# A change to a kernel

A Trainium2 kernel in Tile. Each change is traced through the code before it is run; then its result is given, and at the end why.

## The reference

~~~python
import numpy as np
import jax
import jax.numpy as jnp
def _softmax(x, axis=-1):
    return jax.nn.softmax(x, axis=axis)
def _gelu(x):
    return jax.nn.gelu(x, approximate=True)
def _silu(x):
    return jax.nn.silu(x)
def _sigmoid(x):
    return jax.nn.sigmoid(x)
def _layernorm(x, axis=-1, eps=1e-5):
    m = jnp.mean(x, axis=axis, keepdims=True)
    v = jnp.var(x, axis=axis, keepdims=True)
    return (x - m) / jnp.sqrt(v + eps)
def _scatter_add(tgt, idx, src, axis=0):
    return tgt.at[idx].add(src)
def _segment_sum(src, seg, n):
    return jax.ops.segment_sum(src, seg, n)
kernel_name = 'mk_adj_seq_d1_adj_256_870abe'
def setup_inputs(seed: int = 0):
    np.random.seed(seed)
    _w = jnp.asarray
    def _rec_inputs():
        import jax
        import jax.numpy as jnp
        _gk = jax.random.key(seed)
        x = -9.806e-05 + 1 * jax.random.normal(jax.random.fold_in(_gk, 1), (16, 1024, 256), jnp.float32)
        _a = jax.random.bernoulli(jax.random.fold_in(_gk, 2), 0.00390625, (1024, 1024))
        _a = jnp.logical_or(_a, jnp.swapaxes(_a, -1, -2))
        _a = jnp.logical_or(_a, jnp.eye(1024, dtype=bool))
        _af = _a.astype(jnp.float32)
        _af = _af * jax.random.uniform(jax.random.fold_in(_gk, 3), (1024, 1024), jnp.float32, 0.05, 0.189921)
        adj = _af
        return x, adj
    x, adj = _rec_inputs()
    def _L0_gnn_setup():
        import jax, jax.numpy as jnp
        import numpy as np
        B, C, D = (16, 128, 256)
        key = jax.random.key(seed)
        ks = jax.random.split(key, 12)
        s = 0.05
        return {'h_t': jax.random.normal(ks[0], (B, C, D), jnp.float32), 'A_a': jax.random.normal(ks[1], (C, C), jnp.float32) * s, 'A_m': jax.random.normal(ks[2], (C, C), jnp.float32) * s, 'W1': jax.random.normal(ks[3], (2 * D, D), jnp.float32) * s, 'b1': jax.random.normal(ks[4], (D,), jnp.float32) * s, 'W2': jax.random.normal(ks[5], (D, 1), jnp.float32) * s, 'b2': jax.random.normal(ks[6], (1,), jnp.float32) * s, 'Wa': jax.random.normal(ks[7], (D, D), jnp.float32) * s, 'ba': jax.random.normal(ks[8], (D,), jnp.float32) * s, 'Wm': jax.random.normal(ks[9], (D, D), jnp.float32) * s, 'bm': jax.random.normal(ks[10], (D,), jnp.float32) * s, 'beta1': jnp.float32(1.0), 'beta2': jnp.float32(1.0), 'beta3': jnp.float32(1.0)}
    _L0_gnn_all = _L0_gnn_setup()
    _L0_gnn_in = {k: v for k, v in _L0_gnn_all.items() if k in ('W1', 'b1', 'W2', 'b2', 'Wa', 'ba', 'Wm', 'bm', 'beta1', 'beta2', 'beta3', )}
    del _L0_gnn_all
    return {
        "x": x,
        "adj": adj,
        "L0_gnn_W1": _L0_gnn_in["W1"],
        "L0_gnn_b1": _L0_gnn_in["b1"],
        "L0_gnn_W2": _L0_gnn_in["W2"],
        "L0_gnn_b2": _L0_gnn_in["b2"],
        "L0_gnn_Wa": _L0_gnn_in["Wa"],
        "L0_gnn_ba": _L0_gnn_in["ba"],
        "L0_gnn_Wm": _L0_gnn_in["Wm"],
        "L0_gnn_bm": _L0_gnn_in["bm"],
        "L0_gnn_beta1": _L0_gnn_in["beta1"],
        "L0_gnn_beta2": _L0_gnn_in["beta2"],
        "L0_gnn_beta3": _L0_gnn_in["beta3"],
    }
def reference(x, adj, L0_gnn_W1, L0_gnn_b1, L0_gnn_W2, L0_gnn_b2, L0_gnn_Wa, L0_gnn_ba, L0_gnn_Wm, L0_gnn_bm, L0_gnn_beta1, L0_gnn_beta2, L0_gnn_beta3):
    import jax
    import jax.numpy as jnp
    def _L0_gnn_ref(h_t, A_a, A_m, W1, b1, W2, b2, Wa, ba, Wm, bm, beta1, beta2, beta3):
        import jax, jax.numpy as jnp
        import numpy as np
        B, C, D = (16, 128, 256)
        d = h_t.shape[-1]
        pre_u = jnp.einsum('bud,dk->buk', h_t, W1[:d])
        pre_v = jnp.einsum('bvd,dk->bvk', h_t, W1[d:])
        hidden = jax.nn.relu(pre_u[:, :, None, :] + pre_v[:, None, :, :] + b1)
        S = jax.nn.sigmoid(jnp.einsum('buvk,ko->buvo', hidden, W2)[..., 0] + b2[0])
        a_t = jnp.einsum('buv,bud->bvd', S * A_a, h_t)
        m_t = jnp.einsum('uv,bud->bvd', A_m, h_t) * h_t
        z_t = beta1 * h_t + beta2 * (jnp.einsum('bvd,de->bve', a_t, Wa) + ba) + beta3 * (jnp.einsum('bvd,de->bve', m_t, Wm) + bm)
        return z_t
    x = _L0_gnn_ref(x, adj, adj, L0_gnn_W1, L0_gnn_b1, L0_gnn_W2, L0_gnn_b2, L0_gnn_Wa, L0_gnn_ba, L0_gnn_Wm, L0_gnn_bm, L0_gnn_beta1, L0_gnn_beta2, L0_gnn_beta3)
    return x
~~~

## The kernel

This version passes the check below. Parts that the changes do not touch are left out, as marked.

~~~python
from contextlib import ExitStack
import concourse.bass as bass
import concourse.tile as tile
from concourse import bass_isa, mybir
from concourse._compat import with_exitstack
FP = mybir.dt.float32
FR = mybir.dt.float32r
I32 = mybir.dt.int32
AF = mybir.ActivationFunctionType
ALU = mybir.AluOpType
AX = mybir.AxisListType
P = 128
@with_exitstack
def kernel_body(
    ctx: ExitStack,
    tc: tile.TileContext,
    x: bass.AP,
    xT: bass.AP,
    adj: bass.AP,
    adjT: bass.AP,
    W1: bass.AP,
    b1: bass.AP,
# ... lines 23 to 32 left out
):
    nc = tc.nc
    B, N, D = x.shape
    NT = N // P
    DC = D // P
    GB = 4
    NG = B // GB
    GD = GB * D
    W = 64
    NW = P // W
    TW = 5
    E = TW * P
    S = 24
    U = W // 2
    Q = 4
    V = W // Q
    QUARTERS = [[0], [0, 1], [1, 2], [2, 3], [3]]
    RC = 5 + S
    BIG = float(N * N)
    assert D == 256 and DC == 2 and NW == 2 and S % 8 == 0 and TW == Q + 1
    const = ctx.enter_context(tc.tile_pool(name="const", bufs=1))
    dram = ctx.enter_context(tc.tile_pool(name="dram", bufs=1, space=bass.MemoryType.DRAM))
    table = [dram.tile([N, 2 * GD], FP, name=f"table{g}") for g in range(NG)]
    adj_flat = adjT.rearrange("v (u one) -> (v u) one", one=1)
    x_rows = x.rearrange("b n d -> n b d")
    xT_rows = xT.rearrange("b (c p) n -> p (b c) n", p=P)
    def load_rows(src, n, name, engine=nc.scalar):
        t = const.tile([P, n], FP, name=name)
        engine.dma_start(t, bass.AP(tensor=src.tensor, offset=src.offset, ap=[[0, P], [1, n]]))
        return t
    def load_weights(src, name, engine=nc.scalar):
        t = const.tile([P, DC, D], FP, name=name)
        engine.dma_start(t, src.rearrange("(c p) k -> p c k", p=P))
        return t
# ... lines 67 to 70 left out
    b2_b = load_rows(b2, 1, "b2_b")
    def fixed(shape, name, dt=FP):
        return const.tile(shape, dt, name=name)
# ... lines 74 to 91 left out
    MID = TW // 2
# ... lines 93 to 117 left out
    ahead = sums[:, 0].rearrange("p w q v -> p (w q) v")
# ... lines 119 to 122 left out
    def of(q, n=1):
        return hv[:, :, q:q + n, :].to_broadcast([P, NW, n, V])
# ... lines 125 to 139 left out
    nc.vector.tensor_scalar(edge, inw, 0.0, None, ALU.is_equal)
    def spread(parts, v):
        nc.vector.tensor_copy(parts, v)
        nc.vector.tensor_tensor(parts[W:], v[W:], parts[W:].bitcast(FP), ALU.subtract)
        nc.vector.tensor_scalar(parts, parts.bitcast(FP), edge, None, ALU.mult)
    b1_p = fixed([P, D], "b1_p", FR)
    bias_p = fixed([P, D], "bias_p", FR)
    uidx = const.tile([P, NT * NW, TW], I32, name="uidx")
    vidx = const.tile([P, NT * NW, TW], I32, name="vidx")
    val = const.tile([P, NT * NW, TW], FP, name="val")
    onehot = const.tile([P, NT * NW, 2 * Q, V], mybir.dt.bfloat16, name="onehot")
    whose = const.tile([P, NT * NW, E], mybir.dt.uint8, name="whose")
    thr = const.tile([P, NT], FP, name="thr")
    rest = const.tile([P, NT], FP, name="rest")
    nc.gpsimd.memset(val, 0.0)
    turns = const.tile([P, NT + 1], I32, name="turns")
    main = ctx.enter_context(ExitStack())
    gat = main.enter_context(tc.tile_pool(name="gat", bufs=1))
    one = main.enter_context(tc.tile_pool(name="one", bufs=1))
    big = main.enter_context(tc.tile_pool(name="big", bufs=2))
    hts = main.enter_context(tc.tile_pool(name="hts", bufs=NT + 2))
    hta = main.enter_context(tc.tile_pool(name="hta", bufs=2))
    wk = main.enter_context(tc.tile_pool(name="wk", bufs=3))
    psc = main.enter_context(tc.tile_pool(name="psc", bufs=2, space=bass.MemoryType.PSUM))
    psa = main.enter_context(tc.tile_pool(name="psa", bufs=1, space=bass.MemoryType.PSUM))
    psm = main.enter_context(tc.tile_pool(name="psm", bufs=2, space=bass.MemoryType.PSUM))
    def small(name):
        return psm.tile([P, 512], FP, name="misc")
    def aside(vt):
        return psc.tile([P, GD], FP, name="pc") if vt < EARLY - 1 else small("pl")
    NF = 7
    EARLY = 4
    fetched = []
    for i in range(NF):
        fetched.append(gat.tile([P, 2 * GD], FP, name=f"fetched{i}"))
    def lists(vt):
        key = fetched[vt + 1][:, :N] if vt < EARLY else big.tile([P, N], FP, name="key", bufs=1)
        (nc.sync if 2 <= vt < EARLY else nc.gpsimd).dma_start(key, adjT[vt * P:(vt + 1) * P, :])
        yield "load"
        R = wk.tile([P, RC], FP, name="R", bufs=4)
        top = R[:, 5:5 + S]
        count = wk.tile([P, 1], FP, name="count", bufs=4)
        unread = one.tile([P, N], mybir.dt.uint8, name="unread")
        for c in range(0, N, N if vt < EARLY else N // 2):
            c = slice(c, c + (N if vt < EARLY else N // 2))
            nc.vector.scalar_tensor_tensor(key[:, c], key[:, c], 0.0, ukey[:, c], ALU.not_equal, ALU.mult)
            yield "op"
        yield "slot"
        nc.scalar.activation(unread, key, AF.Sign, accum_out=count)
        yield "cut"
        cand = wk.tile([P, N // P, 8], FP, name="cand", bufs=2)
        for c in range(N // P):
            nc.vector.max(cand[:, c, :], key[:, c * P:(c + 1) * P])
            if c < N // P - 1:
                yield "op"
        yield "cut"
        cut = wk.tile([P, 1], FP, name="cut", bufs=2)
        nc.vector.tensor_reduce(cut, cand[:, :, 7], AX.X, ALU.max)
        yield "op"
        keys = cand.rearrange("p c e -> p (c e)")
        nc.vector.scalar_tensor_tensor(keys, keys, cut, keys, ALU.is_ge, ALU.mult)
        yield "op"
        for s in range(0, S, 8):
            nc.vector.max(top[:, s:s + 8], keys)
            yield "op"
            if s + 8 < S:
                nc.vector.scalar_tensor_tensor(keys, keys, top[:, s + 7:s + 8], keys, ALU.is_lt, ALU.mult)
                yield "op"
        used = wk.tile([P, S], FP, name="used", bufs=4)
        nc.vector.tensor_scalar(used, top, 0.0, None, ALU.is_gt, ALU.add, accum_out=R[:, 0:1])
        yield "op"
        nc.vector.tensor_scalar(R[:, 2:3], row, float(N), float(vt * P * N), ALU.mult, ALU.add)
# ... lines 212 to 217 left out
        for i in range(4):
            nc.tensor.matmul(pw[:, i:i + 1], sums[:, i].rearrange("p w q v -> p (w q v)"), R[:, 0:1],
                             start=True, stop=True)
        yield "wait"
        first = R[:, 1:2]
        from_ = wk.tile([P, 1], FP, name="from", bufs=4)
        nc.vector.tensor_scalar(from_, pw[:, 1:2], base, low_, ALU.add, ALU.max)
        yield "op"
        nc.vector.scalar_tensor_tensor(first, from_, high_, pw[:, 0:1], ALU.min, ALU.add)
        yield "op"
        nc.vector.tensor_scalar(from_, pw[:, 2:3], second_, since, ALU.add, ALU.max)
        yield "op"
        nc.vector.tensor_tensor(from_, pw[:, 3:4], from_, ALU.max)
        yield "op"
        held = wk.tile([P, 1], FP, name="held", bufs=4)
        nc.vector.tensor_scalar(held, first, -1.0, until, ALU.mult, ALU.add)
        yield "op"
        nc.vector.tensor_scalar(held, held, 0.0, R[:, 0:1], ALU.max, ALU.min)
        yield "op"
        nc.vector.scalar_tensor_tensor(held, first, from_, held, ALU.is_ge, ALU.mult)
        yield "op"
        nc.vector.tensor_tensor(R[:, 0:1], held, first, ALU.add)
        yield "op"
        nc.vector.tensor_tensor(rest[:, vt:vt + 1], count, held, ALU.subtract)
        yield "cut"
        mark = big.tile([P, E], FP, name="made", bufs=1)
        nc.vector.tensor_scalar(mark, slot, R[:, 0:1], None, ALU.is_lt)
        yield "op"
        none = wk.tile([P, 1], FP, name="none", bufs=4)
        nc.vector.tensor_scalar(none, held, 0.0, float(N + 1), ALU.is_equal, ALU.mult)
        yield "op"
        nc.vector.tensor_scalar(held, held, -1.0, None, ALU.add)
        yield "op"
        nc.vector.scalar_tensor_tensor(mark, slot, first, mark, ALU.is_ge, ALU.mult)
        yield "op"
        last = wk.tile([P, 1], FP, name="last", bufs=4)
        nc.vector.scalar_tensor_tensor(used, nth, held, top, ALU.is_equal, ALU.mult, accum_out=last)
        yield "op"
        nc.vector.tensor_tensor(thr[:, vt:vt + 1], last, none, ALU.add)
        yield "op"
        RR = wk.tile([P, NW, RC], FP, name="RR", bufs=2)
        few = wk.tile([P, E], mybir.dt.uint8, name="few", bufs=2)
        yield "slot"
        nc.scalar.copy(few, mark)
        for w, mine in enumerate((soon, late)):
            nc.vector.tensor_scalar(RR[:, w, :], R, mine, None, ALU.mult)
        yield "step"
        for w in range(NW):
            for h in range(2):
                (nc.gpsimd if vt < EARLY else nc.scalar).dma_start(whose[h * W:(h + 1) * W, vt * NW + w, :], few[w * W:(w + 1) * W])
        pe = aside(vt)
        for j in range(TW):
            nc.tensor.matmul(pe[:, j * NW * RC:(j + 1) * NW * RC], mark[:, j * P:(j + 1) * P],
                             RR.rearrange("p w r -> p (w r)"), start=True, stop=True)
        M = NW * TW
        L = wk.tile([P, M, RC], FP, name="L", bufs=2)
        nc.scalar.copy(L.rearrange("p (w j) r -> p w j r", w=NW),
                       pe[:, :M * RC].rearrange("p (j w r) -> p w j r", w=NW, r=RC))
        yield "wait"
        s_of = wk.tile([P, M], FP, name="s_of", bufs=2)
        nc.vector.tensor_tensor(s_of, slot_of.rearrange("p w j -> p (w j)"), L[:, :, 1], ALU.subtract)
        yield "op"
        eq = wk.tile([P, M, S], FP, name="eq", bufs=1)
        nc.vector.tensor_tensor(eq, nth.unsqueeze(1).to_broadcast([P, M, S]),
                                s_of.unsqueeze(2).to_broadcast([P, M, S]), ALU.is_equal)
        yield "op"
        nc.vector.tensor_tensor(eq, eq, L[:, :, 5:], ALU.mult)
        yield "op"
        k_of = wk.tile([P, M], FP, name="k_of", bufs=2)
        nc.vector.tensor_reduce(k_of, eq, AX.X, ALU.add)
        yield "op"
        sl = slice(vt * NW, (vt + 1) * NW)
        nc.vector.tensor_scalar(uidx[:, sl].rearrange("p w j -> p (w j)"), k_of, -1.0, float(N), ALU.mult, ALU.add)
        yield "op"
        nc.vector.tensor_tensor(k_of, L[:, :, 2], k_of, ALU.subtract)
        yield "op"
        nc.vector.scalar_tensor_tensor(k_of, L[:, :, 3], -BIG, k_of, ALU.mult, ALU.add)
# ... lines 295 to 307 left out
    wanted = []
    def fetch_val(n):
        for i, j in wanted[:n]:
            nc.gpsimd.indirect_dma_start(
                out=val[:, i, j:j + 1], out_offset=None, in_=adj_flat,
                in_offset=bass.IndirectOffsetOnAxis(ap=vidx[:, i, j:j + 1], axis=0),
                bounds_check=N * N - 1, oob_is_err=False)
        del wanted[:n]
    longest = const.tile([P, NT], FP, name="longest")
    def count_rest():
        most = const.tile([P, 1], FP, name="most")
        nc.vector.tensor_reduce(most, longest, AX.X, ALU.max)
        nc.vector.tensor_copy(turns[:, :NT], longest)
        nc.vector.tensor_copy(turns[:, NT:], most)
    due = {}
    def after(step, f):
        due.setdefault(step, []).append(f)
    FIRST = 6
    order = [(g, vt) for some in (range(FIRST), range(FIRST, NT)) for g in range(2) for vt in some]
# ... lines 327 to 330 left out
    def load_hT(k):
        g, nt = k
        hTs[k] = hta.tile([P, GB, DC, P], FP, name="hT_") if k in aside_ else hts.tile([P, GB, DC, P], FP, name="hT")
        nc.sync.dma_start(hTs[k].rearrange("p b c n -> p (b c) n"),
                          xT_rows[:, g * GB * DC:(g + 1) * GB * DC, nt * P:(nt + 1) * P])
    def copy_h(k, engine=nc.scalar):
        g, nt = k
        engine.dma_start(table[g][nt * P:(nt + 1) * P, GD:].rearrange("n (b d) -> n b d", b=GB),
                            x_rows[nt * P:(nt + 1) * P, g * GB:(g + 1) * GB, :])
    def half_product(p, hT, wt, h, begun):
        for bb in range(2):
            for i in range(DC):
                nc.tensor.matmul(p[:, bb * D:(bb + 1) * D], hT[:, 2 * h + bb, i, :], wt[:, i, :],
                                 start=(i == 0 and not begun), stop=(i == DC - 1), skip_group_check=begun)
    def add_row(p, parts):
        nc.tensor.matmul(p, unit, parts.unsqueeze(1).to_broadcast([P, 2, D]),
                         start=True, stop=False, skip_group_check=True)
    def rows(k, tab=None):
        g, nt = k
        tab = big.tile([P, GD], FP, name="tab", bufs=1) if tab is None else tab
        for h in range(2):
            step = yield
            c = slice(2 * h * D, (2 * h + 2) * D)
            p = small("p")
            half_product(p, hTs[k], w_u, h, False)
            nc.scalar.copy(tab[:, c], p)
            if h == 1 and k in again:
                del hTs[k]
        after(step + 1, lambda: nc.sync.dma_start(table[g][nt * P:(nt + 1) * P, :GD], tab))
    cuts = {}
    def halves(k):
        X = cuts[k] = big.tile([P, NW, GD], FR, name="X")
        low = one.tile([P, GD], FP, name="low")
# ... lines 364 to 378 left out
    main.enter_context(tc.manual_schedule(
        engines={engines.PE, engines.DVE, engines.Activation, engines.Pool, engines.SP}))
    def do(step):
        for f in due.pop(step, ()):
            f()
    def go(gen, step):
        try:
            gen.send(step)
        except StopIteration:
            pass
    T = TW * NW
    BS = NG * NT
    def where(n):
        k, s = divmod(n, T)
        w, j = divmod(s, TW)
        return k, *order[k], w, j
    def fetch(n):
        k, g, vt, w, j = where(n)
        nc.gpsimd.indirect_dma_start(
            out=fetched[n % NF], out_offset=None, in_=table[g],
            in_offset=bass.IndirectOffsetOnAxis(ap=uidx[:, vt * NW + w, j:j + 1], axis=0),
            bounds_check=N - 1, oob_is_err=False)
    def whole(pieces):
        return (said for said in pieces if said not in ("op", "slot"))
    made = [whole(lists(vt)) if vt < EARLY else lists(vt) for vt in range(NT)]
    turn = [(g, vt) for g in range(2) for vt in (*range(FIRST, NT), *range(FIRST))]
    tabs = [fetched[0][:, :GD], fetched[NF - 1][:, :GD], *(f[:, GD:] for f in fetched)]
# ... lines 406 to 411 left out
    COPIES = 2
# ... lines 413 to 417 left out
    piece = None
    parts = halves(0)
    for t, turns_ in enumerate(script):
        step = t - 100
# ... lines 422 to 442 left out
    do(len(script) - 100)
    def scale_late():
        nc.vector.tensor_scalar(ba_b, ba_b, be2, None, ALU.mult)
        nc.vector.scalar_tensor_tensor(bias, bias, be3, ba_b, ALU.mult, ALU.add)
        spread(bias_p, bias)
        nc.vector.tensor_scalar(w_a, w_a, be2, None, ALU.mult)
        nc.vector.tensor_scalar(w_m, w_m, be3, None, ALU.mult)
    ts, gates = {}, {}
    marks, pcs, accs, evs, hbs, LTs, lefts = {}, {}, {}, {}, {}, {}, {}
    def load_mark(q):
        marks[q] = big.tile([P, E], FR, name="mark")
        nc.scalar.copy(marks[q], whose[:, order[q // NW][1] * NW + q % NW, :])
    def expand(n):
        k, g, vt, w, j = where(n)
        pcs[n] = psc.tile([P, GD], FP, name="pc")
        for h in range(2):
            c = slice(2 * h * D, (2 * h + 2) * D)
            nc.tensor.matmul(pcs[n][:, c], marks[n // TW][:, j * P:(j + 1) * P], cuts[k][:, w, c],
                             start=True, stop=True)
    def left_adj(n):
        k, g, vt, w, j = where(n)
        i = vt * NW + w
        m = len(QUARTERS[j])
        o = max(2 * j - 1, 0)
        lefts[n] = wk.tile([P, 2, 2 * GB, V], FP, name="left")
        nc.scalar.activation(lefts[n][:, :m, 1::GB, :],
                             onehot[:, i, o:o + m, :].unsqueeze(2).to_broadcast([P, m, GB // 2, V]),
                             AF.Copy, scale=val[:, i, j:j + 1])
    running = []
    def piece_of(r, n):
        said = next(r[0], None)
        if said is None:
            running.remove(r)
        else:
            r[1:] = said not in ("slot", "step"), n + {"load": 4, "wait": 2, "slot": 1, "step": 1}.get(said, 0)
    def fill(n, gap=True):
        for r in running:
            if r[1] == gap and r[2] <= n:
                piece_of(r, n)
                break
    def add(n):
        ts[n] = t = fetched[n % NF][:, :GD]
        nc.vector.tensor_tensor(t, t, pcs.pop(n), ALU.add)
    def gate(n):
        t = ts.pop(n).rearrange("p (b d) -> p b d", b=GB)
        sc = wk.tile([P, GB], FP, name="sc")
        for b in range(GB):
            fill(n)
            nc.vector.scalar_tensor_tensor(t[:, b, :], t[:, b, :], 0.0, w2_b,
                                           ALU.max, ALU.mult, accum_out=sc[:, b:b + 1])
        gates[n] = wk.tile([P, 1, GB, 1], FP, name="gt")
        nc.scalar.activation(gates[n].rearrange("p i b j -> p (i b j)"), sc, AF.Sigmoid, bias=b2_b)
    def weigh(n):
        m = len(QUARTERS[n % TW])
        left = lefts[n]
        nc.gpsimd.tensor_tensor(left[:, :m, ::2, :], left[:, :m, 1:2, :].to_broadcast([P, m, GB, V]),
                                gates.pop(n).to_broadcast([P, m, GB, V]), ALU.mult)
    def aggregate(n):
        k, g, vt, w, j = where(n)
        left, f = lefts.pop(n), fetched[n % NF]
        for i, q in enumerate(QUARTERS[j]):
            h, r = divmod(q, 2)
            first = j == h * MID and r == 0
            if first:
                accs[h] = psa.tile([P, 2, D], FP, name=f"acc{h}")
            for b in range(GB):
                nc.tensor.matmul(accs[h][b * 2 * V:(b + 1) * 2 * V, r, :],
                                 left[:, i, 2 * b - b % 2:2 * b - b % 2 + 2].rearrange("p k v -> p (k v)"), f[:, GD + b * D:GD + (b + 1) * D],
                                 start=first, stop=(j == q + 1), skip_group_check=True)
    def half_end(n, q):
        evs[q] = one.tile([P, 2, D], FP, name=f"ev{q}")
        nc.scalar.copy(evs[q], accs.pop(q))
    def turn_over(k, w, q, step):
        if w == 0 and q == 0:
            LTs[k] = one.tile([P, GB, 2, DC, P], FP, name="LT")
        LT = LTs[k]
        pt = small("pt").rearrange("p (r k c v) -> p r k c v", r=2, c=DC, v=V)
        ev = evs.pop(q)
        for i in range(4):
            r, c = divmod(i, DC)
            nc.tensor.transpose(pt[:, r, :, c, :], ev[:, r, c * P:(c + 1) * P], ident)
        v = slice(w * W + q * U, w * W + (q + 1) * U)
        r = (w * W + q * U) // V
        nc.scalar.copy(LT.rearrange("p b k c (r v) -> p r (b k c) v", v=V)[:, r:r + 2],
                       pt.rearrange("p r k c v -> p r (k c) v"))
        apart = k == BS - 1 and w == NW - 1
        if not apart:
            if not q:
                return
            v = slice(w * W, (w + 1) * W)
        def times_h():
            m = LT.rearrange("p (b two) k c n -> p b (two k c) n", two=2)[:, :, DC:3 * DC, v]
            h = hTs[order[k]].rearrange("p (b two) c n -> p b (two c) n", two=2)[:, :, :, v]
            nc.vector.tensor_tensor(m, m, h, ALU.mult)
            if w == NW - 1 and q == 1:
                del hTs[order[k]]
        after(step + (1 if k == BS - 1 else 2), times_h)
    def block_end(k):
        g, vt = order[k]
        hb = hbs[k]
        for h in range(2):
            for i, wt in ((1, w_a), (0, w_m)):
                step = yield
                if i:
                    pz = small("pz")
                    add_row(pz, bias_p)
                for bb in range(2):
                    for c in range(DC):
                        nc.tensor.matmul(pz[:, bb * D:(bb + 1) * D], LTs[k][:, 2 * h + bb, i if bb else 1 - i, c, :], wt[:, c, :],
                                         start=False, stop=(i == 0 and c == DC - 1), skip_group_check=True)
            sl = slice(2 * h, 2 * h + 2)
            after(step + 1, lambda sl=sl, pz=pz: nc.vector.scalar_tensor_tensor(
                hb[:, sl], hb[:, sl], be1, pz.rearrange("p (b d) -> p b d", b=2), ALU.mult, ALU.add))
        after(step + 3, lambda: nc.sync.dma_start(
            out[g * GB:(g + 1) * GB, vt * P:(vt + 1) * P, :].rearrange("b p d -> p b d"), hb))
        del hbs[k], LTs[k]
    tails = [(0, W, 0), (0, W, 1), (W, U, 2), (W + U, U, 3)]
    def tail_rows(t, v, m, f):
        g, vt = order[BS - 1]
        for i in range(P // m):
            b = g * GB + i + (f * P // m if m == W else 0)
            yield hbs[BS - 1][i * m:(i + 1) * m, f, :], t[b, vt * P + v:vt * P + v + m, :]
    def tail(parts, step):
        LT, hb = LTs[BS - 1], hbs[BS - 1]
        v, m, f = parts[0]
        c = P // m
        pz = small("pz")
        n = len(parts) * D
        nc.tensor.matmul(pz[:, :n], unit, bias_p.unsqueeze(1).to_broadcast([P, len(parts), D]),
                         start=True, stop=False, skip_group_check=True)
        for i, wt in enumerate((w_m, w_a)):
            for r in range(len(parts)):
                for d in range(DC):
                    for b in range(c):
                        bb = r * c + b
                        nc.tensor.matmul(pz[b * m:(b + 1) * m, r * D:(r + 1) * D], LT[:, bb, i if bb % 2 else 1 - i, d, v:v + m],
                                         wt[:, d, :], start=False, stop=(i == 1 and d == DC - 1), skip_group_check=True)
            if i == 0:
                step = yield
        def add():
            z = hb[:, f:f + len(parts), :]
            nc.vector.scalar_tensor_tensor(z, z, be1, pz[:, :n].rearrange("p (r d) -> p r d", d=D), ALU.mult, ALU.add)
            for part in parts:
                for i, (z, o) in enumerate(tail_rows(out, *part)):
                    (nc.scalar if i % 2 else nc.sync).dma_start(o, z)
        after(step + 1, add)
    advance = {0: (3,), 2: (3,), 4: (3,)}
    start_list = dict(zip((0, 16, 48, 88), range(EARLY, NT)))
    loads, at = {}, {}
    def plan(blocks, ns):
        for k, (load, *pieces) in zip(blocks, ns):
            loads[load] = k
            at.update((n, k) for n in pieces)
    plan(turn[NT:], ((0, 5, 8), (6, 12, 15), (12, 18, 22), (17, 25, 28), (24, 32, 35), (31, 38, 42), (38, 45, 48),
                     (43, 50, 52)))
    plan([(2, vt) for vt in range(NT)], ((60 + 10 * i, 68 + 10 * i, 71 + 10 * i) for i in range(NT)))
    plan([(3, vt) for vt in range(NT)], ((141, 149, 151), (149, 158, 161), *((153 + 10 * i, 161 + 10 * i, 168 + 10 * i)
                                                                             for i in range(2, NT - 1)), (222, 230, 232)))
    plan(again, ((103,), (113,), (125,), (133,)))
    begun = set(turn[:NT])
    end = parts = piece = last = None
    load_mark(0)
    for n in range(2):
        expand(n)
    left_adj(0)
    total = BS * T
    add(0)
    for n in range(total + 2):
        k, s = divmod(n, T)
        if n + 2 < total:
            expand(n + 2)
        if 1 <= n <= total:
            weigh(n - 1)
        if n + 1 < total:
            add(n + 1)
        if 1 <= n <= total:
            aggregate(n - 1)
            fetch_val(2)
            if n - 1 + NF < total:
                fetch(n - 1 + NF)
            if n % TW in (0, MID + 1):
                half_end(n - 1, 0 if n % TW else 1)
        if n < total:
            gate(n)
            if n + 1 < total:
                left_adj(n + 1)
        if n % TW == 1 and n // TW + 1 < total // TW:
            load_mark(n // TW + 1)
        do(n)
        if n == 1:
            w_a = load_weights(Wa, "w_a", nc.sync)
            w_m = load_weights(Wm, "w_m", nc.sync)
            bias = load_rows(bm, D, "bias", nc.sync)
            ba_b = load_rows(ba, D, "ba_b", nc.sync)
            be1 = load_rows(beta1, 1, "be1", nc.sync)
            be2 = load_rows(beta2, 1, "be2", nc.sync)
            be3 = load_rows(beta3, 1, "be3", nc.sync)
            after(10, scale_late)
        if s == 0 and 0 < k < BS:
            hbs[k - 1] = big.tile([P, GB, D], FP, name="h_blk", bufs=1)
            g, vt = order[k - 1]
            nc.sync.dma_start(hbs[k - 1], x_rows[vt * P:(vt + 1) * P, g * GB:(g + 1) * GB, :])
        if n == total - 6:
            hbs[BS - 1] = hts.tile([P, GB, DC, P], FP, name="hT").rearrange("p b c n -> p b (c n)")
            for v, m, f in tails:
                for h, o in tail_rows(x, v, m, f):
                    nc.sync.dma_start(h, o)
        for i in advance.get(n, ()):
            next(made[i], None)
        if n in start_list:
            running.append([made[start_list[n]], True, n])
            piece_of(running[-1], n)
        fill(n, False)
        if (s == 1 and 0 < k < BS) or n == total:
            turn_over(k - 1, 1, 1, n)
        if s in (3, 4, 5, 6) and 0 < k < BS:
            if s == 3:
                end = block_end(k - 1)
                next(end)
            go(end, n)
        if s == 7 and k < BS:
            turn_over(k, 0, 0, n)
            turn_over(k, 0, 1, n)
        if s == 9 and k < BS:
            turn_over(k, 1, 0, n)
        if n == total - 2:
            end = tail(tails[:2], n)
            next(end)
        elif n == total - 1:
            go(end, n)
        elif n >= total:
            end = tail([tails[2 + n - total]], n)
# ... lines 675 to 689 left out
        if n in at:
            if at[n] != last:
                last = at[n]
                piece = rows(last)
                next(piece)
            go(piece, n)
        if n == 120:
            nc.gpsimd.partition_all_reduce(longest, rest, P, bass_isa.ReduceOp.max)
            after(n + 12, count_rest)
    do(total + 2)
    assert not due and not hTs and all(next(x, None) is None for x in made)
    main.close()
    any_left = nc.values_load(turns[0:1, NT:NT + 1], min_val=0, max_val=N,
                              skip_runtime_bounds_check_because="a count of at most N")
    with tc.If(any_left > 0):
        with ExitStack() as s2:
            fb = s2.enter_context(tc.tile_pool(name="fb", bufs=1))
            fw = s2.enter_context(tc.tile_pool(name="fw", bufs=2))
            fps = s2.enter_context(tc.tile_pool(name="fps", bufs=1, space=bass.MemoryType.PSUM))
            for vt in range(NT):
                hb = fb.tile([P, B, D], FP, name="fb_h")
                nc.sync.dma_start(hb, x_rows[vt * P:(vt + 1) * P, :, :])
                pvb = fb.tile([P, B, D], FP, name="fb_pv")
                for b in range(B):
                    hT = fw.tile([P, DC, P], FP, name="fb_hT")
                    nc.sync.dma_start(hT, xT_rows[:, b * DC:(b + 1) * DC, vt * P:(vt + 1) * P])
                    pp = fps.tile([P, D], FP, name="fb_pp")
# ... lines 717 to 719 left out
                adj_b = fb.tile([P, N], FP, name="fb_adj")
                nc.sync.dma_start(adj_b, adjT[vt * P:(vt + 1) * P, :])
                key = fb.tile([P, N], FP, name="fb_key")
                nc.vector.scalar_tensor_tensor(key, adj_b, 0.0, ukey, ALU.not_equal, ALU.mult)
                nc.vector.scalar_tensor_tensor(key, key, thr[:, vt:vt + 1], key, ALU.is_lt, ALU.mult)
                am = fb.tile([P, 2, B, D], FP, name="fb_am")
                nc.vector.memset(am, 0.0)
                f = fb.tile([P, 2 * GD], FP, name="fb_f")
# ... lines 728 to 730 left out
                with tc.For_i(0, n_turns, 1):
                    top = fw.tile([P, 8], FP, name="fb_top")
                    nc.vector.max(top, key)
                    idx = fw.tile([P, 1], I32, name="fb_idx")
                    nc.vector.tensor_scalar(idx, top[:, 0:1], -1.0, float(N), ALU.mult, ALU.add)
                    v1 = fw.tile([P, 1], FP, name="fb_val")
                    pick = fw.tile([P, N], FP, name="fb_pick", bufs=1)
# ... lines 738 to 740 left out
                    for g in range(NG):
# ... lines 742 to 745 left out
                        sc = fw.tile([P, GB], FP, name="fb_sc")
                        for b in range(GB):
                            hid = fw.tile([P, D], FP, name="fb_hid")
# ... lines 749 to 751 left out
                        wt = fw.tile([P, GB], FP, name="fb_wt")
# ... lines 753 to 764 left out
                for b in range(B):
                    pt = fps.tile([P, 2, DC, P], FP, name="fb_pt")
                    lt = fw.tile([P, 2, DC, P], FP, name="fb_lt")
# ... lines 768 to 771 left out
                    pz = fps.tile([P, D], FP, name="fb_pz")
# ... lines 773 to 778 left out
_W = ["W1", "b1", "W2", "b2", "Wa", "ba", "Wm", "bm", "beta1", "beta2", "beta3"]
_OUTS = [((16, 1024, 256), "float32")]
def kernel(**inputs):
# ... lines 782 to 793 left out
    for name, a in laid.items():
        a = _np.ascontiguousarray(a)
        arrays[f"in_{name}_dram"] = a
        args.append(nc.dram_tensor(f"in_{name}_dram", a.shape, _mybir.dt.from_np(a.dtype), kind="ExternalInput").ap())
    for i, (shape, dtype) in enumerate(_OUTS):
        dt = _mybir.dt.from_np(_np.dtype(dtype))
        args.append(nc.dram_tensor(f"out_{i}_dram", shape, dt, kind="ExternalOutput").ap())
# ... lines 801 to 805 left out
~~~

## The check

Each version is built for the chip and then run in the instruction-level simulator with its race detector on. The run must end, and the outputs must be finite and agree with the reference within bounds. A version can fail by a data race, a semaphore race, a deadlock, NaN or inf, wrong values, a read of memory that it has not written, or a refusal by the build. The simulator fills memory that was never written with NaN and refuses most reads of bytes that still belong to an earlier tile. Tile gives a tile its slot at its first write; tiles of one tag take their slots in the order in which the code first writes them, while other ready work may be reordered; a deadlock over slots is found when the kernel is built.

## Change 1, to the kernel above

~~~diff
--- before.py
+++ after.py
@@ -160,6 +160,9 @@
     hts = main.enter_context(tc.tile_pool(name="hts", bufs=NT + 2))
     hta = main.enter_context(tc.tile_pool(name="hta", bufs=2))
     wk = main.enter_context(tc.tile_pool(name="wk", bufs=3))
+    lst = ExitStack()
+    lists_done = lst.close
+    lst = lst.enter_context(tc.tile_pool(name="lst", bufs=1))
     psc = main.enter_context(tc.tile_pool(name="psc", bufs=2, space=bass.MemoryType.PSUM))
     psa = main.enter_context(tc.tile_pool(name="psa", bufs=1, space=bass.MemoryType.PSUM))
     psm = main.enter_context(tc.tile_pool(name="psm", bufs=2, space=bass.MemoryType.PSUM))
@@ -168,18 +171,19 @@
     def aside(vt):
         return psc.tile([P, GD], FP, name="pc") if vt < EARLY - 1 else small("pl")
     NF = 7
+    at_slot, free = {}, list(range(NF))
     EARLY = 4
     fetched = []
     for i in range(NF):
         fetched.append(gat.tile([P, 2 * GD], FP, name=f"fetched{i}"))
     def lists(vt):
-        key = fetched[vt + 1][:, :N] if vt < EARLY else big.tile([P, N], FP, name="key", bufs=1)
+        key = fetched[vt + 1][:, :N] if vt < EARLY else lst.tile([P, N], FP, name="key", bufs=1)
         (nc.sync if 2 <= vt < EARLY else nc.gpsimd).dma_start(key, adjT[vt * P:(vt + 1) * P, :])
         yield "load"
-        R = wk.tile([P, RC], FP, name="R", bufs=4)
+        R = lst.tile([P, RC], FP, name="R", bufs=4)
         top = R[:, 5:5 + S]
-        count = wk.tile([P, 1], FP, name="count", bufs=4)
-        unread = one.tile([P, N], mybir.dt.uint8, name="unread")
+        count = lst.tile([P, 1], FP, name="count", bufs=4)
+        unread = lst.tile([P, N], mybir.dt.uint8, name="unread")
         for c in range(0, N, N if vt < EARLY else N // 2):
             c = slice(c, c + (N if vt < EARLY else N // 2))
             nc.vector.scalar_tensor_tensor(key[:, c], key[:, c], 0.0, ukey[:, c], ALU.not_equal, ALU.mult)
@@ -187,13 +191,13 @@
         yield "slot"
         nc.scalar.activation(unread, key, AF.Sign, accum_out=count)
         yield "cut"
-        cand = wk.tile([P, N // P, 8], FP, name="cand", bufs=2)
+        cand = lst.tile([P, N // P, 8], FP, name="cand", bufs=2)
         for c in range(N // P):
             nc.vector.max(cand[:, c, :], key[:, c * P:(c + 1) * P])
             if c < N // P - 1:
                 yield "op"
         yield "cut"
-        cut = wk.tile([P, 1], FP, name="cut", bufs=2)
+        cut = lst.tile([P, 1], FP, name="cut", bufs=2)
         nc.vector.tensor_reduce(cut, cand[:, :, 7], AX.X, ALU.max)
         yield "op"
         keys = cand.rearrange("p c e -> p (c e)")
@@ -205,7 +209,7 @@
             if s + 8 < S:
                 nc.vector.scalar_tensor_tensor(keys, keys, top[:, s + 7:s + 8], keys, ALU.is_lt, ALU.mult)
                 yield "op"
-        used = wk.tile([P, S], FP, name="used", bufs=4)
+        used = lst.tile([P, S], FP, name="used", bufs=4)
         nc.vector.tensor_scalar(used, top, 0.0, None, ALU.is_gt, ALU.add, accum_out=R[:, 0:1])
         yield "op"
         nc.vector.tensor_scalar(R[:, 2:3], row, float(N), float(vt * P * N), ALU.mult, ALU.add)
@@ -220,7 +224,7 @@
                              start=True, stop=True)
         yield "wait"
         first = R[:, 1:2]
-        from_ = wk.tile([P, 1], FP, name="from", bufs=4)
+        from_ = lst.tile([P, 1], FP, name="from", bufs=4)
         nc.vector.tensor_scalar(from_, pw[:, 1:2], base, low_, ALU.add, ALU.max)
         yield "op"
         nc.vector.scalar_tensor_tensor(first, from_, high_, pw[:, 0:1], ALU.min, ALU.add)
@@ -229,7 +233,7 @@
         yield "op"
         nc.vector.tensor_tensor(from_, pw[:, 3:4], from_, ALU.max)
         yield "op"
-        held = wk.tile([P, 1], FP, name="held", bufs=4)
+        held = lst.tile([P, 1], FP, name="held", bufs=4)
         nc.vector.tensor_scalar(held, first, -1.0, until, ALU.mult, ALU.add)
         yield "op"
         nc.vector.tensor_scalar(held, held, 0.0, R[:, 0:1], ALU.max, ALU.min)
@@ -240,23 +244,23 @@
         yield "op"
         nc.vector.tensor_tensor(rest[:, vt:vt + 1], count, held, ALU.subtract)
         yield "cut"
-        mark = big.tile([P, E], FP, name="made", bufs=1)
+        mark = lst.tile([P, E], FP, name="made", bufs=1)
         nc.vector.tensor_scalar(mark, slot, R[:, 0:1], None, ALU.is_lt)
         yield "op"
-        none = wk.tile([P, 1], FP, name="none", bufs=4)
+        none = lst.tile([P, 1], FP, name="none", bufs=4)
         nc.vector.tensor_scalar(none, held, 0.0, float(N + 1), ALU.is_equal, ALU.mult)
         yield "op"
         nc.vector.tensor_scalar(held, held, -1.0, None, ALU.add)
         yield "op"
         nc.vector.scalar_tensor_tensor(mark, slot, first, mark, ALU.is_ge, ALU.mult)
         yield "op"
-        last = wk.tile([P, 1], FP, name="last", bufs=4)
+        last = lst.tile([P, 1], FP, name="last", bufs=4)
         nc.vector.scalar_tensor_tensor(used, nth, held, top, ALU.is_equal, ALU.mult, accum_out=last)
         yield "op"
         nc.vector.tensor_tensor(thr[:, vt:vt + 1], last, none, ALU.add)
         yield "op"
-        RR = wk.tile([P, NW, RC], FP, name="RR", bufs=2)
-        few = wk.tile([P, E], mybir.dt.uint8, name="few", bufs=2)
+        RR = lst.tile([P, NW, RC], FP, name="RR", bufs=2)
+        few = lst.tile([P, E], mybir.dt.uint8, name="few", bufs=2)
         yield "slot"
         nc.scalar.copy(few, mark)
         for w, mine in enumerate((soon, late)):
@@ -270,20 +274,20 @@
             nc.tensor.matmul(pe[:, j * NW * RC:(j + 1) * NW * RC], mark[:, j * P:(j + 1) * P],
                              RR.rearrange("p w r -> p (w r)"), start=True, stop=True)
         M = NW * TW
-        L = wk.tile([P, M, RC], FP, name="L", bufs=2)
+        L = lst.tile([P, M, RC], FP, name="L", bufs=2)
         nc.scalar.copy(L.rearrange("p (w j) r -> p w j r", w=NW),
                        pe[:, :M * RC].rearrange("p (j w r) -> p w j r", w=NW, r=RC))
         yield "wait"
-        s_of = wk.tile([P, M], FP, name="s_of", bufs=2)
+        s_of = lst.tile([P, M], FP, name="s_of", bufs=2)
         nc.vector.tensor_tensor(s_of, slot_of.rearrange("p w j -> p (w j)"), L[:, :, 1], ALU.subtract)
         yield "op"
-        eq = wk.tile([P, M, S], FP, name="eq", bufs=1)
+        eq = lst.tile([P, M, S], FP, name="eq", bufs=1)
         nc.vector.tensor_tensor(eq, nth.unsqueeze(1).to_broadcast([P, M, S]),
                                 s_of.unsqueeze(2).to_broadcast([P, M, S]), ALU.is_equal)
         yield "op"
         nc.vector.tensor_tensor(eq, eq, L[:, :, 5:], ALU.mult)
         yield "op"
-        k_of = wk.tile([P, M], FP, name="k_of", bufs=2)
+        k_of = lst.tile([P, M], FP, name="k_of", bufs=2)
         nc.vector.tensor_reduce(k_of, eq, AX.X, ALU.add)
         yield "op"
         sl = slice(vt * NW, (vt + 1) * NW)
@@ -394,8 +398,9 @@
         return k, *order[k], w, j
     def fetch(n):
         k, g, vt, w, j = where(n)
+        at_slot[n] = free.pop(0)
         nc.gpsimd.indirect_dma_start(
-            out=fetched[n % NF], out_offset=None, in_=table[g],
+            out=fetched[at_slot[n]], out_offset=None, in_=table[g],
             in_offset=bass.IndirectOffsetOnAxis(ap=uidx[:, vt * NW + w, j:j + 1], axis=0),
             bounds_check=N - 1, oob_is_err=False)
     def whole(pieces):
@@ -447,7 +452,6 @@
         spread(bias_p, bias)
         nc.vector.tensor_scalar(w_a, w_a, be2, None, ALU.mult)
         nc.vector.tensor_scalar(w_m, w_m, be3, None, ALU.mult)
-    ts, gates = {}, {}
     marks, pcs, accs, evs, hbs, LTs, lefts = {}, {}, {}, {}, {}, {}, {}
     def load_mark(q):
         marks[q] = big.tile([P, E], FR, name="mark")
@@ -464,7 +468,7 @@
         i = vt * NW + w
         m = len(QUARTERS[j])
         o = max(2 * j - 1, 0)
-        lefts[n] = wk.tile([P, 2, 2 * GB, V], FP, name="left")
+        lefts[n] = wk.tile([P, 2, 2 * GB - 1, V], FP, name="left", bufs=5)
         nc.scalar.activation(lefts[n][:, :m, 1::GB, :],
                              onehot[:, i, o:o + m, :].unsqueeze(2).to_broadcast([P, m, GB // 2, V]),
                              AF.Copy, scale=val[:, i, j:j + 1])
@@ -481,25 +485,24 @@
                 piece_of(r, n)
                 break
     def add(n):
-        ts[n] = t = fetched[n % NF][:, :GD]
+        t = fetched[at_slot[n]][:, :GD]
         nc.vector.tensor_tensor(t, t, pcs.pop(n), ALU.add)
     def gate(n):
-        t = ts.pop(n).rearrange("p (b d) -> p b d", b=GB)
+        m = len(QUARTERS[n % TW])
+        t = fetched[at_slot[n]][:, :GD].rearrange("p (b d) -> p b d", b=GB)
         sc = wk.tile([P, GB], FP, name="sc")
         for b in range(GB):
             fill(n)
             nc.vector.scalar_tensor_tensor(t[:, b, :], t[:, b, :], 0.0, w2_b,
                                            ALU.max, ALU.mult, accum_out=sc[:, b:b + 1])
-        gates[n] = wk.tile([P, 1, GB, 1], FP, name="gt")
-        nc.scalar.activation(gates[n].rearrange("p i b j -> p (i b j)"), sc, AF.Sigmoid, bias=b2_b)
-    def weigh(n):
-        m = len(QUARTERS[n % TW])
-        left = lefts[n]
-        nc.gpsimd.tensor_tensor(left[:, :m, ::2, :], left[:, :m, 1:2, :].to_broadcast([P, m, GB, V]),
-                                gates.pop(n).to_broadcast([P, m, GB, V]), ALU.mult)
+        gt = wk.tile([P, GB], FP, name="gt")
+        nc.scalar.activation(gt, sc, AF.Sigmoid, bias=b2_b)
+        for b in range(GB):
+            nc.scalar.activation(lefts[n][:, :m, 2 * b, :], lefts[n][:, :m, 1 + b // 2 * GB, :],
+                                 AF.Copy, scale=gt[:, b:b + 1])
     def aggregate(n):
         k, g, vt, w, j = where(n)
-        left, f = lefts.pop(n), fetched[n % NF]
+        left, f = lefts.pop(n), fetched[at_slot[n]]
         for i, q in enumerate(QUARTERS[j]):
             h, r = divmod(q, 2)
             first = j == h * MID and r == 0
@@ -536,7 +539,7 @@
             nc.vector.tensor_tensor(m, m, h, ALU.mult)
             if w == NW - 1 and q == 1:
                 del hTs[order[k]]
-        after(step + (1 if k == BS - 1 else 2), times_h)
+        after(step + (1 if k == BS - 1 or w else 2), times_h)
     def block_end(k):
         g, vt = order[k]
         hb = hbs[k]
@@ -553,7 +556,7 @@
             sl = slice(2 * h, 2 * h + 2)
             after(step + 1, lambda sl=sl, pz=pz: nc.vector.scalar_tensor_tensor(
                 hb[:, sl], hb[:, sl], be1, pz.rearrange("p (b d) -> p b d", b=2), ALU.mult, ALU.add))
-        after(step + 3, lambda: nc.sync.dma_start(
+        after(step + 2, lambda: nc.sync.dma_start(
             out[g * GB:(g + 1) * GB, vt * P:(vt + 1) * P, :].rearrange("b p d -> p b d"), hb))
         del hbs[k], LTs[k]
     tails = [(0, W, 0), (0, W, 1), (W, U, 2), (W + U, U, 3)]
@@ -597,74 +600,24 @@
                      (43, 50, 52)))
     plan([(2, vt) for vt in range(NT)], ((60 + 10 * i, 68 + 10 * i, 71 + 10 * i) for i in range(NT)))
     plan([(3, vt) for vt in range(NT)], ((141, 149, 151), (149, 158, 161), *((153 + 10 * i, 161 + 10 * i, 168 + 10 * i)
-                                                                             for i in range(2, NT - 1)), (222, 230, 232)))
+                                                                             for i in range(2, NT - 1)), (221, 229, 231)))
     plan(again, ((103,), (113,), (125,), (133,)))
     begun = set(turn[:NT])
     end = parts = piece = last = None
-    load_mark(0)
-    for n in range(2):
-        expand(n)
-    left_adj(0)
-    total = BS * T
-    add(0)
-    for n in range(total + 2):
-        k, s = divmod(n, T)
-        if n + 2 < total:
-            expand(n + 2)
-        if 1 <= n <= total:
-            weigh(n - 1)
-        if n + 1 < total:
-            add(n + 1)
-        if 1 <= n <= total:
-            aggregate(n - 1)
-            fetch_val(2)
-            if n - 1 + NF < total:
-                fetch(n - 1 + NF)
-            if n % TW in (0, MID + 1):
-                half_end(n - 1, 0 if n % TW else 1)
-        if n < total:
-            gate(n)
-            if n + 1 < total:
-                left_adj(n + 1)
-        if n % TW == 1 and n // TW + 1 < total // TW:
-            load_mark(n // TW + 1)
-        do(n)
-        if n == 1:
-            w_a = load_weights(Wa, "w_a", nc.sync)
-            w_m = load_weights(Wm, "w_m", nc.sync)
-            bias = load_rows(bm, D, "bias", nc.sync)
-            ba_b = load_rows(ba, D, "ba_b", nc.sync)
-            be1 = load_rows(beta1, 1, "be1", nc.sync)
-            be2 = load_rows(beta2, 1, "be2", nc.sync)
-            be3 = load_rows(beta3, 1, "be3", nc.sync)
-            after(10, scale_late)
-        if s == 0 and 0 < k < BS:
-            hbs[k - 1] = big.tile([P, GB, D], FP, name="h_blk", bufs=1)
-            g, vt = order[k - 1]
-            nc.sync.dma_start(hbs[k - 1], x_rows[vt * P:(vt + 1) * P, g * GB:(g + 1) * GB, :])
-        if n == total - 6:
-            hbs[BS - 1] = hts.tile([P, GB, DC, P], FP, name="hT").rearrange("p b c n -> p b (c n)")
-            for v, m, f in tails:
-                for h, o in tail_rows(x, v, m, f):
-                    nc.sync.dma_start(h, o)
-        for i in advance.get(n, ()):
-            next(made[i], None)
-        if n in start_list:
-            running.append([made[start_list[n]], True, n])
-            piece_of(running[-1], n)
-        fill(n, False)
-        if (s == 1 and 0 < k < BS) or n == total:
+    def products(n, k, s):
+        nonlocal end, parts, piece, last
+        if (s == 2 and 0 < k < BS) or n == total:
             turn_over(k - 1, 1, 1, n)
-        if s in (3, 4, 5, 6) and 0 < k < BS:
-            if s == 3:
+        if s in (4, 5, 6, 7) and 0 < k < BS:
+            if s == 4:
                 end = block_end(k - 1)
                 next(end)
             go(end, n)
-        if s == 7 and k < BS:
+        if s == (8 if n < total - T else 7) and k < BS:
             turn_over(k, 0, 0, n)
             turn_over(k, 0, 1, n)
-        if s == 9 and k < BS:
-            turn_over(k, 1, 0, n)
+        if (s == 0 and 0 < k < BS) or n == total - 1:
+            turn_over(k - (s == 0), 1, 0, n)
         if n == total - 2:
             end = tail(tails[:2], n)
             next(end)
@@ -693,6 +646,85 @@
                 piece = rows(last)
                 next(piece)
             go(piece, n)
+    load_mark(0)
+    for n in range(2):
+        expand(n)
+    left_adj(0)
+    total = BS * T
+    ROOM, MORE = 110, 1
+    ahead = NF
+    add(0)
+    def refill():
+        nonlocal ahead
+        while free and ahead < total:
+            fetch(ahead)
+            ahead += 1
+    def gather_in(n):
+        aggregate(n)
+        free.append(at_slot.pop(n))
+        fetch_val(2)
+        refill()
+        if (n + 1) % TW in (0, MID + 1):
+            half_end(n, 0 if (n + 1) % TW else 1)
+    done = 0
+    for n in range(total + 2):
+        k, s = divmod(n, T)
+        if n < total - 3:
+            last_in = n - 1 if n % 2 else done
+        else:
+            last_in = n
+        while done < min(last_in, total):
+            gather_in(done)
+            done += 1
+        if n % TW == 1 and n // TW + 1 < total // TW:
+            load_mark(n // TW + 1)
+        if n < 120:
+            if n + 2 < total:
+                expand(n + 2)
+            products(n, k, s)
+        if n + 1 < total:
+            add(n + 1)
+        if n < total:
+            gate(n)
+            if n + 1 < total:
+                left_adj(n + 1)
+        do(n)
+        if n >= 120 and n + 2 < total:
+            expand(n + 2)
+        if n == 1:
+            w_a = load_weights(Wa, "w_a", nc.sync)
+            w_m = load_weights(Wm, "w_m", nc.sync)
+            bias = load_rows(bm, D, "bias", nc.sync)
+            ba_b = load_rows(ba, D, "ba_b", nc.sync)
+            be1 = load_rows(beta1, 1, "be1", nc.sync)
+            be2 = load_rows(beta2, 1, "be2", nc.sync)
+            be3 = load_rows(beta3, 1, "be3", nc.sync)
+            after(10, scale_late)
+        if s == 0 and 0 < k < BS:
+            hbs[k - 1] = big.tile([P, GB, D], FP, name="h_blk", bufs=1)
+            g, vt = order[k - 1]
+            nc.sync.dma_start(hbs[k - 1], x_rows[vt * P:(vt + 1) * P, g * GB:(g + 1) * GB, :])
+        if n == total - 6:
+            hbs[BS - 1] = hts.tile([P, GB, DC, P], FP, name="hT").rearrange("p b c n -> p b (c n)")
+            for v, m, f in tails:
+                for h, o in tail_rows(x, v, m, f):
+                    nc.sync.dma_start(h, o)
+        for i in advance.get(n, ()):
+            next(made[i], None)
+        if n in start_list:
+            running.append([made[start_list[n]], True, n])
+            piece_of(running[-1], n)
+        fill(n, False)
+        if n >= 120:
+            products(n, k, s)
+        if n == ROOM:
+            assert not running and all(next(x, None) is None for x in made)
+            lists_done()
+            more = main.enter_context(tc.tile_pool(name="more", bufs=1))
+            for i in range(MORE):
+                free.append(len(fetched))
+                fetched.append(more.tile([P, 2 * GD], FP, name=f"fetched{len(fetched)}"))
+            refill()
         if n == 120:
             nc.gpsimd.partition_all_reduce(longest, rest, P, bass_isa.ReduceOp.max)
             after(n + 12, count_rest)
~~~

### Trace

1. The diff, hunk by hunk.
 - A pool `lst` (SBUF, bufs=1) opens after `wk`, on its own ExitStack; `lists_done = lst.close` keeps the closer.
 - `at_slot, free = {}, list(range(NF))` is added.
 - The SBUF tiles of `lists` move from `big`, `wk` and `one` to `lst`, with bufs kept.
 - `fetch` takes its slot by `free.pop(0)` instead of `n % NF`.
 - `ts, gates` and `weigh` go. `left` becomes `[P, 2, 2*GB-1, V]` with bufs=5. `gate` writes the weighted slots on ScalarE.
 - `add`, `gate` and `aggregate` index `fetched[at_slot[n]]`.
 - `times_h` comes one step earlier for w=1, and the store of `hb` at step+2.
 - The plan's last triple is (221, 229, 231).
 - The loop is rebuilt: `products`, `refill`, `gather_in`, and at n=110 `lists_done()`, a pool `more` and an eighth fetch slot.

2. `left` shape. Written indices in `left_adj` are `1::GB`, so 1 and 5 of 7: two entries, matching the broadcast `GB // 2`. `gate` writes `2 * b` = 0, 2, 4, 6 from `1 + b // 2 * GB` = 1, 1, 5, 5. `aggregate` reads `2*b - b%2` and the next: b=0 gives 0,1; b=1 gives 1,2; b=2 gives 4,5; b=3 gives 5,6. Index 3 is never written, and no slice reads it. The old `weigh` read `[:, :m, 1:2, :]` with `::2`; the actual one-hot copies sat at 1 and 5 then too. All reads are written.

3. ScalarE operands in `gate`: output `[P, m, V]` fp32 in SBUF, input the same shape, scale `gt[:, b:b+1]`, a per-partition `[P,1]` pointer. The Trainium skill's ScalarE page allows scale as a `[128,1]` pointer operand. The ACT-written `gt` read by the next ACT instruction is a same-engine dependency; it goes through tiles, so Tile sees it. Legal.

4. Does `gate(n)` meet `lefts[n]`? `left_adj(0)` precedes the loop; `left_adj(n+1)` follows `gate(n)`. So it exists at n. `aggregate(n)` comes at a later trip. In the tail, `last_in = n` for n ≥ total-3.

5. Trips of `done`. total = NG*NT*T = 4*8*10 = 320, given TW=5, NW=2.
 - n=0: `last_in` = done = 0.
 - n=1: last_in 0.
 - n=2: done=0, nothing.
 - n=3: last_in 2, aggregates 0 and 1.
 - n=5: aggregates 2 and 3.
 - n=317 (total-3): last_in 317; done was 314 after n=315 (316 adds none), so 314, 315 and 316 run. n=318: 317. n=319: 318. n=320: 319. n=321: min(321, 320), none.
 All gated first: `gate(n)` runs at trip n and the aggregate of n at trip ≥ n+1.

6. `left` live count with bufs=5. At odd n the aggregates of n-3 and n-2 come first, then `left_adj(n+1)`. Before trip n=3: lefts 0, 1, 2, 3 are allocated (3 at n=2). At n=3, 0 and 1 leave, 4 is made. At n=4 there are 2, 3, 4, 5. At n=316: done=314, live 314, 315, 316, 317. Four at most, under 5. No slot wait in circle here.

7. Slots in `fetch`. `free` begins as all 7 and `ahead = NF`, so fetches 0..6 must come from the setup script (partly left out: kernel). Those calls pop 0..6 in order if they run in order, which agrees with `n % NF`. One hazard: `tabs` and keys use `fetched` buffers by fixed index in the setup; with in-order fetches the map is unchanged. After n=3, gather_in(0) appends slot 0 and fetch(7) takes it, then slot 1 for fetch(8). With FIFO use it stays `n % NF` until n=110.
 Does `add(n+1)` find `at_slot[n+1]`? At n=2: add(3), slots 0..6 fetched. At n=4: add(5); ahead=9. Always at least 3 ahead. The last: fetch(319) is issued while slots free; with 8 slots it comes earlier. `at_slot.pop(n)` comes after `aggregate`, and `add` and `gate` precede it. Ends well.

8. The indirect gather with `bounds_check=N-1, oob_is_err=False` into the new eighth tile: out-of-bounds rows would leave old bytes unwritten, and fetched7 is fresh memory. In the passing code such rows would keep data that an earlier tenant wrote. Are indices in bounds? `uidx = -k_of + N`; for an empty slot k_of=0 and index = N = 1024 > 1023, so the row is skipped. Then fetched7 partitions of empty slots are never written, and hold either NaN or the bytes of earlier `lst` tiles. `add` reads `t` on all 128 partitions, and `aggregate` reads the GD: half as the moving operand; the weight is 0 there, yet 0 × NaN = NaN.
 Is the index of an empty slot really N? `k_of` sums `eq * L[:, :, 5:]`; for a slot that no vertex owns, `mark` is 0, so L rows are 0, s_of = slot_of - 0, and nth may match but is multiplied by 0: k_of=0, uidx=1024. `vidx` adds `L[:, :, 3] * -BIG`-style terms (lines partly left out: lists), and `val` is memset to 0.0 for just such skips.

9. Are there empty slots? Slots per window: E = 640 for 128 vertices; edges per vertex average about 1 + 1023 × 0.0078 ≈ 9, so 64 vertices hold ≈ 575 per window of 640. The ranges `from_`, `high_`, `low_` place lists by quarter, so some slots almost surely stay empty. Hence likely rows that some gather into the eighth slot skips.

10. What did the setup do for the first seven? `tabs` lists `fetched[0][:, :GD]`, `fetched[6][:, :GD]` and `f[:, GD:]` of all, and keys fill `fetched[1..4][:, :N]`, so both halves of most were written with finite data; a write of slot 5's first half or of slot 6's second half is not seen (partly left out: kernel). That care shows finite residue is what makes skipped rows harmless. For `more` the diff prints no memset or any write between `more.tile` and `refill()`. The tile's first write is the gather itself.

11. Is the eighth slot reached by an `add`? At n=110, `free` gets 7 and `refill` calls fetch(ahead). gather_in at n=109 left done=108, ahead=115; so fetch(115) goes to fetched7, and `add(115)` reads it at n=114. Tile 115: k=11, s=5, w=1, j=0. Whether that precise tile has an empty slot is not certain, but about 25 tiles use that slot.

12. Could the simulator treat the gather as writing the whole tile? A skipped row is not moved, so the bytes stay. They are either NaN from never-written memory or bytes of the closed `lst` pool, of which the simulator refuses a read. The first reader is VectorE's `tensor_tensor` in `add`.

13. Pool order at `lists_done()`. `lst` opened after `wk` and before the PSUM pools; closing it out of order among PSUM pools leaves it the last SBUF pool. `fb` pools open after `main.close()`. `more` takes 2*GD*4 = 8 KiB per partition; `lst` holds key 4 KiB, unread 1, made 2.5, L ≈ 2.3, RR, few and more, above 8 KiB in sum. Space closes. The assertion `not running` at n=110 with the last list started at 88 cannot be counted fully, as parts of `lists` are left out.

14. Remaining moves. `turn_over(k-1, 1, 1)` at s=2 follows half_end of n-1 = T-1 at odd n: n=10k+1 aggregates n-3 and n-2, that is 10k-2 and 10k-1, so ev1 exists by s=1. Turn (1,0) at s=0: quarter end at tile 10k-3 (n+1 ≡ 3 mod 5 for tile 7), aggregated at 10k-1. Fine. s=7 or 8 for w=0: tile 4 is aggregated at s=7, and ev0 and ev1 are each one tag: ev0 of w=0 (tile 2, at s=5) is read at s=8 before tile 7's at s=9, and in the last block at s=7 before tile 7's at s=8. Good. `times_h` step+1 lands at s=3, before block_end at s=4. h_blk: the store comes after step+2 from s=7, at s=9, before the next load at s=0.

15. Weighing. Ordering, slots and shapes close. The eighth gather buffer has rows that the bounds check skips, with nothing written first, and `add` reads every row; this is met from n≈114 on nearly any data. The forecast is a refused read of stale or unwritten bytes; NaN is the close alternative.

Verdict before the run: it reads memory that it has not written, or goes out of bounds (chance of passing: 14 in 100).

### Result

The version passed the check. It also gave the right result on a Trainium2 chip.

## Why change 1 passed

A near version produced NaN or inf:

~~~text
NonfiniteError: table3_63 has 11264 nan elements, 4.296875% of the runs that the gather moves
~~~

From that version to this one:

~~~diff
--- before.py
+++ after.py
@@ -601,5 +601,5 @@
     plan([(2, vt) for vt in range(NT)], ((60 + 10 * i, 68 + 10 * i, 71 + 10 * i) for i in range(NT)))
     plan([(3, vt) for vt in range(NT)], ((141, 149, 151), (149, 158, 161), *((153 + 10 * i, 161 + 10 * i, 168 + 10 * i)
-                                                                             for i in range(2, NT - 1)), (220, 228, 230)))
+                                                                             for i in range(2, NT - 1)), (221, 229, 231)))
     plan(again, ((103,), (113,), (125,), (133,)))
     begun = set(turn[:NT])
@@ -652,5 +652,5 @@
     left_adj(0)
     total = BS * T
-    ROOM, MORE = 140, 1
+    ROOM, MORE = 110, 1
     ahead = NF
     add(0)
~~~

The place that broke in the near version is `plan`, which fills the dict `at` by trip number: `at.update((n, k) for n in pieces)`. A trip given twice keeps only the later block. For block (3, 6) the formula with i = 6 gives load 213 and pieces 221 and 228. This version gives block (3, 7) pieces 229 and 231, so all four trips differ. The load trip 221 goes into `loads`, a separate dict.

The near version's `(220, 228, 230)` also claims 228. At trip 228 `at[n] != last` then replaces the generator of (3, 6) after one half. Its `after(step + 1, ...)` store is never registered, so 128 rows of `table[3]` keep an unwritten first half.

The message fits. 11264 is 11 × 1024, the `:GD` half of 11 rows, and 4.296875% of 128 × 2 × 1024 elements. The rule comes from the code.

The passing store of (3, 7) is issued at `do(232)`. If the blocks of group 3 start at tile 240, as the plan suggests, `fetch(240)` comes at trip 235, after it. `ROOM` plays no part in that collision.

The trace in hindsight. No step visited `plan`. Step 1 listed "(221, 229, 231)", but no later step expanded `153 + 10 * i, 161 + 10 * i, 168 + 10 * i` to i = 6 and compared the keys in `at`. That would have shown 228 taken and 229 and 231 free.

Steps 12 and 15 went wrong; what steps 10 and 11 state of the slot and its trips stands. Step 9 gives 640 slots to 128 vertices, but `whose` holds `E` slots for each window of `W` = 64, as the same step's count of 575 assumes. Skipped rows of the eighth slot were taken as NaN or a refused read because no memset precedes the gather. Yet step 13 itself has `more` opened after `lists_done()`, where more than 8 KiB of `lst` was freed. Likely the tile lies on those bytes, which are not shown to be all finite, and the gather, naming the whole tile as `out`, takes over the bytes. `val` is memset to 0.0, so finite residue adds nothing. The simulator run shows no NaN and no refused read from that slot. Which bytes lie under it is not printed, so the placement stays likely. The passing version has those skipped rows, if any slot is empty, without failing.

To carry over. When a schedule kept in a dict keyed by trip number is shifted by one, expand the neighbouring entries and check that no key is claimed twice, since `update` drops the earlier one without an error. Before calling a fresh tile's skipped rows NaN, find which freed pool lies under it.
